# A change to a kernel

A Trainium2 kernel in raw Bass. Each change is traced through the code before it is run; then its result is given, and at the end why.

## The inputs

From the reference program:

~~~python
kernel_name = 'mk_early_fusion_d2_tok_img256_r4_ecc6dc'
~~~

The reference program's inputs, by name, type and shape:

~~~text
x: float32 [8, 1, 1024, 64]
txt: float32 [8, 32, 64]
L0_tok_d_gamma_batched: float32 [1024, 1024]
L0_tok_Wq: float32 [64, 64]
L0_tok_bq: float32 [64]
L0_tok_Wk: float32 [64, 64]
L0_tok_bk: float32 [64]
L0_tok_Wv: float32 [64, 64]
L0_tok_bv: float32 [64]
L0_tok_Wo: float32 [64, 64]
L0_tok_bo: float32 [64]
L0_tok_prelu_a: float32 []
L0_attn_qkv_w: float32 [64, 192]
L0_attn_qkv_b: float32 [192]
L0_attn_proj_w: float32 [64, 64]
L0_attn_proj_b: float32 [64]
L0_attn_rpb_table: float32 [127, 8]
L0_ffn_gate_w: float32 [64, 16]
L0_ffn_gate_b: float32 [16]
L0_ffn_w1: float32 [16, 64, 128]
L0_ffn_b1: float32 [16, 128]
L0_ffn_w2: float32 [16, 128, 64]
L0_ffn_b2: float32 [16, 64]
L0_ffn_gamma: float32 [64]
L0_ffn_beta: float32 [64]
L1_attn_Wq: float32 [64, 64]
L1_attn_Wkv: float32 [128, 64]
L1_attn_Wproj: float32 [64, 64]
L1_attn_bproj: float32 [64]
L1_ffn_ln1_w: float32 [64]
L1_ffn_ln2_w: float32 [64]
L1_ffn_wq: float32 [64, 64]
L1_ffn_wk: float32 [32, 64]
L1_ffn_wv: float32 [32, 64]
L1_ffn_wo: float32 [64, 64]
L1_ffn_router_w: float32 [8, 64]
L1_ffn_w1: float32 [8, 170, 64]
L1_ffn_w2: float32 [8, 64, 170]
L1_ffn_w3: float32 [8, 170, 64]
~~~

## The kernel

This version passes the check below. Parts that the changes do not touch are left out, as marked.

~~~python
from contextlib import ExitStack
import numpy as np
import concourse.bass as bass
from concourse import mybir
F32 = mybir.dt.float32
BF16 = mybir.dt.bfloat16
U32 = mybir.dt.uint32
ALU = mybir.AluOpType
ACT = mybir.ActivationFunctionType
AX = mybir.AxisListType
P = 128
B = 8
TX = 1024
TT = 32
N = TX + TT
C = 64
NT = 9
FULL = 8
# ... lines 19 to 23 left out
class Names:
    def __init__(self, nc, ctx, stage):
        self.nc, self.ctx, self.stage = nc, ctx, stage
    def sb(self, name, shape, dt=F32):
        return self.ctx.enter_context(self.nc.sbuf_tensor(f"{self.stage}_{name}", shape, dt))
    def sems(self, *names):
        made = [self.ctx.enter_context(self.nc.semaphore(f"{self.stage}_{n}")) for n in names]
        self.ctx.callback(self.clear, made)
        return made
    def pool_dma(self, const, n):
        return [const["ctx"].enter_context(self.nc.semaphore(f"{self.stage}_pool_dma{i}")) for i in range(n)]
# ... lines 35 to 44 left out
def build_constants(nc, const):
    with ExitStack() as ctx:
        nm = Names(nc, ctx, "cst")
        zeroed, made = nm.sems("zeroed", "made")
# ... lines 49 to 58 left out
def at_least(eng, sem, value):
    if not isinstance(value, int) or value > 0:
        eng.wait_ge(sem, value)
def by_two(eng, step):
    step(0, 0, True, False)
    with eng.Fori(0, (B - 2) // 2) as it:
        for u in range(2):
            step(it * 2 + (1 + u), (1 + u) % 2, False, False)
    step(B - 1, (B - 1) % 2, False, True)
def two_ahead(eng, step):
    with eng.Fori(0, (B - 2) // 2) as it:
        for u in range(2):
            step(it * 2 + u, u, True)
    for b in range(B - 2, B):
        step(b, b % 2, False)
def arrived(eng, sems, b, par, n=1):
    eng.wait_ge(sems[par], (b // 2 + 1) * 16 * n if isinstance(b, int) else (b - par) * 8 * n + 16 * n)
def token_mix(nc, a, const, ps, h_out):
# ... lines 77 to 80 left out
    ACC, SIDE = (2, 3), (5, 6, 7)
    QK_BANK, V_BANK = (7, 5, 6, 7), 5
    with ExitStack() as ctx:
        nm = Names(nc, ctx, "mix")
# ... lines 85 to 121 left out
        S = dict(zip(names, nm.sems(*names)))
# ... lines 123 to 134 left out
        def _(sp):
# ... lines 136 to 145 left out
            def load(b, par):
                sp.dma_start(x[:, par, :, :], a["x"][bass.ds(b, 1), 0].rearrange("b (t p) c -> p (b t) c", p=P))\
                    .then_inc(x_in[par], 16)
# ... lines 149 to 241 left out
            def step(b, par, first, last):
                for n in range(NS):
                    scores(b, par, n + 2, last)
                    if n % 2:
                        weigh(b, par, n // 2)
                    beside(b, par, first, last, n, end_parts, front_parts)
# ... lines 248 to 303 left out
            def step(b, par, first, last):
                if not first:
                    end(b - 1, 1 - par)
                    end_rows(b - 1, 1 - par)
                if not last:
                    front(b + 1, 1 - par)
# ... lines 310 to 358 left out
            def step(b, par, first, last):
                for n in range(NS):
                    dve.wait_ge(S["s_mm"], b * NS + n + 1)
                    at_least(dve, S["pv_mm"], b * nt + n // 2 - 1)
                    dve.tensor_tensor(g[:, n % 4, :], ps[:, n % 2, :], gamT[:, n // 2, (n % 2) * BANK:(n % 2 + 1) * BANK],
                                      ALU.mult).then_inc(S["g_made"], 1)
                    beside(b, par, first, last, n, end_parts, front_parts)
# ... lines 366 to 380 left out
def ln_scale(dve, stats, var, rstd, sq, sems, k, n):
    var_made, root_made, rstd_made = sems
# ... lines 383 to 385 left out
def heads_prep(nc, a, const, ps, h_in, qt_d, kt_d, v_d, vt_d):
    H, D = 8, 8
    R = 64
    with ExitStack() as ctx:
        nm = Names(nc, ctx, "pre")
        h = nm.sb("h", [P, 2, NT, C])
        bst = nm.sb("bst", [P, NT, 6])
        stats = nm.sb("stats", [P, NT, 2])
        var = nm.sb("var", [P, NT])
        sq = nm.sb("sq", [P, NT])
        rstd = nm.sb("rstd", [P, NT])
        xn = nm.sb("xn", [P, NT, C])
# ... lines 398 to 414 left out
        h_in_s = nm.sems("h_in0", "h_in1")
        v_out = nm.sems("v_out0", "v_out1")
        block = ctx.enter_context(nc.Block())
        h_b = h_in.rearrange("(b n) c -> b n c", n=N)
# ... lines 419 to 421 left out
        def parts(x, m, slot0, n, step=1):
# ... lines 423 to 426 left out
        def _(sp):
# ... lines 428 to 431 left out
            def load(b, par):
                src = h_b[bass.ds(b, 1), :, :]
                sp.dma_start(h[:, par, 0:FULL, :], src[:, 0:TX, :].rearrange("b (t p) c -> p (b t) c", p=P)).then_inc(h_in_s[par], 16)
                for r in (0, TT):
                    sp.dma_start(h[r:r + TT, par, FULL, :], src[:, TX:N, :].rearrange("b n c -> (b n) c")).then_inc(h_in_s[par], 16)
            def step(b, par, ahead):
                if ahead:
                    sp.wait_ge(xn_made, (b + 1) * NT)
                    load(b + 2, par)
                sp.wait_ge(hi_made, (b + 1) * NB)
                sp.wait_ge(vt_made, b + 1)
                for u in range(4):
                    sp.dma_start(v_d[bass.ds(b, 1)].rearrange("b u p (t s d) -> p (b u) t s d", s=2, d=32)[:, u, :, :, :],
                                 v[:, par, :, 2 * u:2 * u + 2, :]).then_inc(v_out[par], 16)
                sp.dma_start(vt_d[bass.ds(b, 1)].rearrange("b p n -> p (b n)"), vt[:, :, :].rearrange("p h d -> p (h d)")).then_inc(vt_out, 16)
                sp.wait_ge(qt_cp, b * 4 + 4)
                sp.wait_ge(tail_cp, b * 2 + 2)
                sp.dma_start(qt_d[bass.ds(b, 1)].rearrange("b u p n -> p (b u) n"), qT[:, :, :]).then_inc(q_out, 16)
                sp.wait_ge(kt_cp, b * 4 + 4)
                sp.dma_start(kt_d[bass.ds(b, 1)].rearrange("b u p n -> p (b u) n"), kT[:, :, :]).then_inc(k_out, 16)
# ... lines 452 to 528 left out
        def _(act):
            act.wait_ge(ones_set, 5)
            def root(b):
                act.wait_ge(var_made, b + 1)
                act.activation(sq[:, :], var[:, :], ACT.Sqrt).then_inc(root_made, 1)
# ... lines 534 to 567 left out
        def _(dve):
# ... lines 569 to 587 left out
            def norm(b, par):
                arrived(dve, h_in_s, b, par, 3)
                for t in range(NT):
                    st = dve.bn_stats(bst[:, t, :], h[:, par, t, :])
# ... lines 592 to 594 left out
                for t in range(NT):
                    st = dve.bn_aggr(stats[:, t, :], bst[:, t, :])
# ... lines 597 to 611 left out
            def step(b, par, first, last):
                if not last:
                    norm(b + 1, 1 - par)
                for m in range(NB):
# ... lines 616 to 619 left out
                    for s, (x, has) in enumerate(((qs, 0), (ks, 1))):
                        if m >= 2:
                            dve.wait_ge(low_made, b * 2 * NB + 2 * (m - 2) + s + 1)
                        got = ps[:, 3 + m, 0:n * 3 * C].rearrange("p (t c) -> p t c", c=3 * C)[:, :, s * C:(s + 1) * C]
# ... lines 624 to 660 left out
def attend(nc, a, const, ps, stage, causal, qt_d, kt_d, v_d, vt_d, o_d, corner=None):
# ... lines 662 to 666 left out
    D = 16 if causal else 8
    DV = D + 1
    groups, maxes = third_groups(causal), max_chunks(causal)
    NG, NC, NM = len(groups), sum(len(g) for _, g in groups), len(maxes)
    RING, MRING = 8, 3
# ... lines 672 to 676 left out
    with ExitStack() as ctx:
        nm = Names(nc, ctx, stage)
# ... lines 679 to 727 left out
        def _(sp):
# ... lines 729 to 731 left out
            def load(it, u):
                bi, pp = pair_of(it, u)
                q_in = qt_d[bi, pp]
                heads = [(qT[:, u, :, :], q_in.rearrange("b w p n -> p (b w) n"))] if causal else \
                    [(qT[s * C:(s + 1) * C, u, s, :], q_in[:, 0, s * C:(s + 1) * C, :].rearrange("b p n -> (b p) n")) for s in range(2)]
                for dst, src in (*heads,
                                 (kT[:, u, :], kt_d[bi, pp].rearrange("b p n -> (b p) n")),
                                 (v[:, u, :, :, :], v_d[bi, pp].rearrange("b p (t s d) -> (b p) t s d", t=NT, s=2)),
                                 (vt[:, u, :, :], vt_d[bi].rearrange("b p (h d) -> (b p) h d", d=32)[:, 2 * pp:2 * pp + 2, :])):
                    sp.dma_start(dst, src).then_inc(loads[u], 16)
# ... lines 742 to 750 left out
        def _(pool):
# ... lines 752 to 761 left out
            def step(it):
                for u in range(U):
                    pool.wait_ge(o_cp, (it * U + u + 1) * 3)
                    for g in range(4):
                        s, par = g // 2, g % 2
                        bi, pp = pair_of(it, u)
                        r = (2 * pp + s) * DV
                        dst = o_d[bi, par, r:r + DV, :].rearrange("b p n -> (b p) n")
                        pool.dma_start(dst, o[32 * g:32 * g + DV, u % 2, :]).then_inc(stored[u % 2], 16)
# ... lines 771 to 775 left out
        def _(pe):
            pe.wait_ge(mask_set if causal else cor_hi, 2 if causal else 3)
            eye = const["eye16"]
            def ring_free(pos, k, last):
                kind, ahead, n = side[pos - MRING]
# ... lines 781 to 814 left out
            def side_step(it, u, pos, last):
                kind, ahead, n = side[pos]
# ... lines 817 to 883 left out
            def step(it, last):
                for u in range(U):
                    for g in range(NG):
                        if u == 0 and g == 0:
                            pe.wait_ge(t_cp, (it * U + 1) * QT)
                            scores(it, 0, 0, last)
                        if g + 1 < NG:
                            scores(it, u, g + 1, last)
                        elif u + 1 < U:
                            pe.wait_ge(t_cp, (it * U + u + 2) * QT)
                            scores(it, u + 1, 0, last)
                        values(it, u, g)
# ... lines 896 to 989 left out
            def step(it, last):
                for u in range(U - 1 if last else U):
                    make(it * U + u + 1, (u + 1) % U)
            make(0, 0)
            body(dve, step)
def project(nc, a, const, ps, stage, heads, D, o_d, w_in_d, bias_d, res_d, h_out, least=None):
    NO = o_d.shape[1]
    DV = D + 1
    HR = heads * DV
    with ExitStack() as ctx:
        nm = Names(nc, ctx, stage)
# ... lines 1001 to 1021 left out
        S = dict(zip(names, nm.sems(*names)))
# ... lines 1023 to 1031 left out
        def _(sp):
# ... lines 1033 to 1037 left out
            def load(b, par):
                at_least(sp, S["sum_made"], b - 1)
                sp.dma_start(o[:, par, :, :], o_d[bass.ds(b, 1)].rearrange("b e r n -> r (b e) n")).then_inc(o_in[par], 16)
            def load_rows(b, par):
                bi = bass.ds(b, 1)
# ... lines 1043 to 1045 left out
            def store(b):
                bi = bass.ds(b, 1)
# ... lines 1048 to 1084 left out
            def step(b, par, first, last):
                rest(b, par)
                if not first:
                    back(b - 1, 1 - par)
                low(b, par)
# ... lines 1090 to 1121 left out
            def step(b, par, first, last):
                front(b, par)
                if not first:
                    back(b - 1, 1 - par)
# ... lines 1126 to 1146 left out
            def step(b, par, first, last):
                hi(b, par)
                if not first:
                    back(b - 1, 1 - par)
                mid(b, par)
# ... lines 1152 to 1160 left out
        def _(dve):
# ... lines 1162 to 1168 left out
            def front(b, par):
                dve.wait_ge(S["ot_mm"], b + 1)
                for i, (t0, t1) in enumerate(SPAN):
                    n = rows(t0)
                    got = ps[0:n, t0 // 7, (t0 % 7) * HR:(t0 % 7 + t1 - t0) * HR].rearrange("p (a d) -> p a d", d=DV)
# ... lines 1174 to 1180 left out
                for i, (t0, t1) in enumerate(SPAN):
                    n = rows(t0)
                    got = ps[0:n, t0 // 7, (t0 % 7) * HR:(t0 % 7 + t1 - t0) * HR].rearrange("p (a d) -> p a d", d=DV)
                    dve.wait_ge(S["rden_made"], b * 3 + i + 1)
                    dve.tensor_tensor(att[0:n, t0:t1, :].rearrange("p t (h d) -> p (t h) d", d=D), got[:, :, 0:D],
                                      rden[0:n, t0:t1, :].rearrange("p t h -> p (t h)").unsqueeze(2)
                                      .broadcast_to([n, (t1 - t0) * heads, D]), ALU.mult).then_inc(S["att_made"], 1)
            def back(b, par):
# ... lines 1189 to 1199 left out
                dve.tensor_tensor(hn[0:TT, FULL, :], ps[0:TT, 6, 0:C], more[0:TT, FULL, :], ALU.add).then_inc(S["hn_made"], 1)
            def step(b, par, first, last):
                if not last:
                    add_parts(b + 1, 1 - par)
                front(b, par)
                if not first:
                    back(b - 1, 1 - par)
            dve.wait_ge(S["wa_made"], 1)
            dve.tensor_tensor(wr[:, :], wf[:, :], wA[:, :], ALU.subtract).then_inc(S["wr_made"], 1)
            dve.wait_ge(S["wb_made"], 1)
            dve.tensor_tensor(wC[C:P, :], wr[C:P, :], wB[C:P, :], ALU.subtract).then_inc(S["wc_made"], 1)
# ... lines 1211 to 1214 left out
MT = 6
# ... lines 1216 to 1218 left out
def moe(nc, a, const, ps, stage, relu, E, h_in, outer, h_out, gate_w, gate_b, norm_w, w1_d, b1_d, w3_d, w2_d, b2_d,
# ... lines 1220 to 1234 left out
    with ExitStack() as ctx:
        nm = Names(nc, ctx, stage)
# ... lines 1237 to 1245 left out
        nw = nm.sb("nw", [P, C])
# ... lines 1247 to 1252 left out
        bst = nm.sb("bst", [P, MT, 6])
        stats = nm.sb("stats", [P, MT, 2])
        var = nm.sb("var", [P, MT])
        sq = nm.sb("sq", [P, MT])
        rstd = nm.sb("rstd", [P, MT])
        sqr = nm.sb("sqr", [P, MT, C])
        xn = nm.sb("xn", [P, 2, MT, C])
# ... lines 1260 to 1298 left out
        S = dict(zip(names, nm.sems(*names)))
        h_sem = nm.sems("h_in0", "h_in1")
        block = ctx.enter_context(nc.Block())
        SIDE = 6
# ... lines 1303 to 1325 left out
        def _(sp):
            for r in (0, C):
                sp.dma_start(wf[r:r + C, 0:hidden], w1_d).then_inc(S["w_in"], 16)
                if not relu:
                    sp.dma_start(wf[r:r + C, hidden:2 * hidden], w3_d).then_inc(S["w_in"], 16)
                sp.dma_start(wf[r:r + C, NW * hidden:WC], gate_w).then_inc(S["w_in"], 16)
            for k in range(2):
                sp.dma_start(h[:, k, :, :], rows_of(h_in, k)).then_inc(h_sem[k], 16)
# ... lines 1334 to 1337 left out
            else:
                sp.dma_start(nw[:, :], norm_w.rearrange("(o c) -> o c", o=1).broadcast_to([P, C])).then_inc(S["vec_in"], 16)
# ... lines 1340 to 1348 left out
            def end_rows(k):
                at_least(sp, S["res_made"], k)
                sp.dma_start(hb[:, :, :], rows_of(h_in if relu else outer, k)).then_inc(S["e_in"], 16)
                if not relu:
                    sp.dma_start(xb[:, :, :], rows_of(h_in, k)).then_inc(S["e_in"], 16)
# ... lines 1354 to 1356 left out
            def step(k, par, first, last):
                if not last and not (isinstance(k, int) and k == MK - 2):
                    sp.wait_ge(S["xn_made"], k + 1)
                    sp.dma_start(h[:, par, :, :], rows_of(h_in, k + 2)).then_inc(h_sem[par], 16)
                end_rows(k)
                if not first:
                    store(k - 1)
# ... lines 1364 to 1371 left out
        def _(pe):
# ... lines 1373 to 1400 left out
            def y_turn(j, par):
                pe.wait_ge(S["y_cp"], j + 1)
                pe.wait_ge(S["wt_cp"], (j + 2) if not (isinstance(j, int) and j == MK - 1) else MK)
# ... lines 1404 to 1456 left out
            def step(k, par, first, last):
                for n in range(NS):
                    up1(k, par, n + 2, last)
                    up2(k, par, n + 1, last)
                    if n % 2:
                        down(k, par, n // 2)
                    beside(k, par, first, last, n, end_parts, route_parts)
# ... lines 1464 to 1476 left out
        def _(act):
            def root(j, par):
                act.wait_ge(S["var_made"], j + 1)
                act.activation(sq[:, :], var[:, :], ACT.Sqrt).then_inc(S["root_made"], 1)
            def hi(j, par):
                act.wait_ge(S["xn_made"], j + 1)
# ... lines 1483 to 1503 left out
            def end_root(j, par):
                act.wait_ge(S["var2_made"], j + 1)
                act.activation(sq2[:, :], var2[:, :], ACT.Sqrt).then_inc(S["root2_made"], 1)
# ... lines 1507 to 1509 left out
            def step(k, par, first, last):
                for n in range(NS):
                    m, r = hr(n // 2), (par * NS + n) % RING
                    act.wait_ge(S["z_mm"], k * NS + n + 1)
                    at_least(act, S["g_made" if relu else "sw_made"], k * NS + n - RING + 1)
                    if relu:
                        act.activation(act1[0:m, r, :], ps[0:m, n % 2, 0:EN], ACT.Relu, bias=b1[0:m, n // 2:n // 2 + 1])\
                            .then_inc(S["act_made"], 1)
                    else:
                        act.activation(act1[0:m, r, :], ps[0:m, n % 2, 0:EN], ACT.Silu).then_inc(S["act_made"], 1)
                    beside(k, par, first, last, n, end_parts, route_parts)
            act.wait_ge(S["w_in"], 16 * 2 * (1 + NW))
# ... lines 1522 to 1532 left out
        def _(dve):
            def made(j, name):
                dve.wait_ge(S[name], j + 1)
            def norm_stats(j, par):
                arrived(dve, h_sem, j, par)
                if relu:
                    for t in range(MT):
                        st = dve.bn_stats(bst[:, t, :], h[:, par, t, :])
                    st.then_inc(S["st_made"], 1)
# ... lines 1542 to 1544 left out
                    for t in range(MT):
                        st = dve.bn_aggr(stats[:, t, :], bst[:, t, :])
                    st.then_inc(S["agg_made"], 1)
                    made(j, "agg_made")
                    dve.tensor_scalar(var[:, :], stats[:, :, 1], LN_EPS, None, ALU.add).then_inc(S["var_made"], 1)
                else:
                    dve.tensor_tensor(sqr[:, :, :], h[:, par, :, :], h[:, par, :, :], ALU.mult).then_inc(S["st_made"], 1)
                    made(j, "st_made")
                    dve.tensor_reduce(stats[:, :, 0], sqr[:, :, :], AX.X, ALU.add).then_inc(S["agg_made"], 1)
                    made(j, "agg_made")
                    dve.tensor_scalar(var[:, :], stats[:, :, 0], 1.0 / C, RMS_EPS, ALU.mult, ALU.add)\
                        .then_inc(S["var_made"], 1)
            def norm(j, par):
                made(j, "root_made")
                dve.reciprocal(rstd[:, :], sq[:, :]).then_inc(S["rstd_made"], 1)
                made(j, "rstd_made")
                for t in range(MT):
                    if relu:
                        st = dve.tensor_scalar(xn[:, par, t, :], h[:, par, t, :], stats[:, t, 0:1], rstd[:, t:t + 1],
                                               ALU.subtract, ALU.mult)
                    else:
                        st = dve.scalar_tensor_tensor(xn[:, par, t, :], h[:, par, t, :], rstd[:, t:t + 1], nw[:, :],
                                                      ALU.mult, ALU.mult)
                st.then_inc(S["xn_made"], 1)
            def rest_(j, par):
                made(j, "hi_made")
                dve.tensor_tensor(rest[:, :, :], xn[:, par, :, :], xs[:, :, 0, :], ALU.subtract).then_inc(S["rest_made"], 1)
            def low(j, par):
                made(j, "mid_made")
                dve.tensor_tensor(xs[:, :, 2, :], rest[:, :, :], xs[:, :, 1, :], ALU.subtract).then_inc(S["low_made"], 1)
            def top_(j, par):
                made(j, "lg_mm")
                got = ps[:, SIDE, 0:MT * E].rearrange("p (t e) -> p t e", e=E)
# ... lines 1578 to 1580 left out
                else:
                    dve.tensor_copy(lg[:, :, :], got).then_inc(S["lg_made"], 1)
                made(j, "lg_made")
                apart(dve, const)
                for t in range(MT):
                    st = dve.max(m8[:, t, :], lg[:, t, :])
                st.then_inc(S["max_made"], 1)
# ... lines 1588 to 1590 left out
                for t in range(MT):
                    st = dve.max_index(i8[:, t, :], m8[:, t, :], lg[:, t, :])
                st.then_inc(S["share_made"], 1)
            def share(j, par):
# ... lines 1595 to 1601 left out
                for i in range(2):
                    st = dve.tensor_tensor(eq[:, i, :, :], iota[:, :].unsqueeze(1).broadcast_to([P, MT, E]),
# ... lines 1604 to 1619 left out
                done(dve.tensor_tensor(wt[:, :, :], top[:, :, :], tot[:, 4, :].unsqueeze(2).broadcast_to([P, MT, E]),
                                       ALU.mult))
                at_least(dve, S["wt_mm"], j)
                dve.tensor_copy(stk[:, :, 0, :], wt[:, :, :]).then_inc(S["stk_made"], 1)
                dve.wait_ge(S["stk_made"], j * 3 + 1)
                done(dve.tensor_tensor(wrest[:, :, :], wt[:, :, :], stk[:, :, 0, :], ALU.subtract))
                dve.tensor_copy(stk[:, :, 1, :], wrest[:, :, :]).then_inc(S["stk_made"], 1)
                dve.wait_ge(S["stk_made"], j * 3 + 2)
                dve.tensor_tensor(stk[:, :, 2, :], wrest[:, :, :], stk[:, :, 1, :], ALU.subtract).then_inc(S["stk_made"], 1)
            SHARES = 9 if relu else 13
            def add(j, par):
                dve.wait_ge(S["e_in"], (j + 1) * NEND)
                made(j, "yt_mm")
                x = xn[:, par, :, :] if relu else xb[:, :, :]
# ... lines 1634 to 1636 left out
                made(j, "add_made")
                if relu:
                    for t in range(MT):
                        st = dve.bn_stats(bst2[:, t, :], y1[:, t, :])
                    st.then_inc(S["end_made"], 1)
                    dve.wait_ge(S["end_made"], j * 6 + 1)
                    apart(dve, const)
                    for t in range(MT):
                        st = dve.bn_aggr(stats2[:, t, :], bst2[:, t, :])
                    st.then_inc(S["end_made"], 1)
                    dve.wait_ge(S["end_made"], j * 6 + 2)
                    dve.tensor_scalar(var2[:, :], stats2[:, :, 1], LN_EPS, None, ALU.add).then_inc(S["var2_made"], 1)
            def end(j, par):
                if relu:
                    made(j, "root2_made")
                    dve.reciprocal(rstd2[:, :], sq2[:, :]).then_inc(S["end_made"], 1)
                    dve.wait_ge(S["end_made"], j * 6 + 3)
                    for t in range(MT):
                        st = dve.tensor_scalar(ln[:, 0, t, :], y1[:, t, :], stats2[:, t, 0:1], rstd2[:, t:t + 1],
                                               ALU.subtract, ALU.mult)
                    st.then_inc(S["end_made"], 1)
                    for i, op in ((0, ALU.mult), (1, ALU.add)):
# ... lines 1659 to 1663 left out
                at_least(dve, S["stored"], j * 16)
                dve.tensor_tensor(res[:, :, :], src, hb[:, :, :], ALU.add).then_inc(S["res_made"], 1)
            end_parts = (("add", add), ("end", end))
            route_parts = (("stats", norm_stats), ("norm", norm), ("rest", rest_), ("low", low), ("top", top_),
                           ("share", share))
            def step(k, par, first, last):
                for n in range(NS):
                    m, r = hr(n // 2), (par * NS + n) % RING
                    src = act1[0:m, r, :]
                    dve.wait_ge(S["act_made"], k * NS + n + 1)
                    dve.wait_ge(S["wb_mm"], k * NS + n + 1)
                    if not relu:
                        dve.tensor_tensor(sw[0:m, r, :], src, ps[0:m, 4 + n % 2, 0:EN], ALU.mult).then_inc(S["sw_made"], 1)
                        dve.wait_ge(S["sw_made"], k * NS + n + 1)
                        dve.wait_ge(S["z3_mm"], k * NS + n + 1)
                        src = sw[0:m, r, :]
                    at_least(dve, S["acc_mm"], k * NH + n // 2 - 1)
                    dve.tensor_tensor(g[0:m, r, :], src, ps[0:m, (4 if relu else 2) + n % 2, 0:EN], ALU.mult)\
                        .then_inc(S["g_made"], 1)
                    beside(k, par, first, last, n, end_parts, route_parts)
            dve.wait_ge(S["wa_made"], 1)
            dve.tensor_tensor(wr[:, :], wf[:, :], wA[:, :], ALU.subtract).then_inc(S["wr_made"], 1)
# ... lines 1686 to 1688 left out
            dve.tensor_tensor(wC[C:P, :], wr[C:P, :], wB[C:P, :], ALU.subtract).then_inc(S["wc_made"], 1)
# ... lines 1690 to 1694 left out
            if relu:
                for x in range(3):
# ... lines 1697 to 1700 left out
                    if x < 2:
                        dve.tensor_tensor(b2[:, (x + 1) % 2, :], b2[:, x % 2, :], b2s[:, x, :], ALU.subtract)\
# ... lines 1703 to 1705 left out
                part(MK - 1, (MK - 1) % 2)
def linear_attn(nc, a, const, ps, h_in, o_d):
    H, D = 8, 8
# ... lines 1709 to 1715 stand in the diff
        sq = nm.sb("sq", [P, NT])
        rstd = nm.sb("rstd", [P, NT])
        xn = nm.sb("xn", [P, NT, C])
# ... lines 1719 to 1725 left out
        qneg = nm.sb("qneg", [C, N])
        qexp = nm.sb("qexp", [C, N])
        qf = nm.sb("qf", [C, N])
# ... lines 1729 to 1739 stand in the diff
        @block.sync
        def _(sp):
            sp.dma_start(wq[:, :], a["L1_attn_WqT"]).then_inc(S["w_in"], 16)
# ... lines 1743 to 1756 stand in the diff
                pool.dma_start(o_d[bass.ds(b, 1), 0].rearrange("b r n -> (b r) n"), o[:, :]).then_inc(S["stored"], 16)
            pool.wait_ge(S["stored"], 16 * B)
        @block.tensor
        def _(pe):
            pe.wait_ge(S["w_in"], 48)
            pe.wait_ge(S["ones_set"], 1)
            with pe.Fori(0, B) as b:
                pe.wait_ge(S["xt_cp"], b * 3)
                for t in range(NT):
                    pe.wait_ge(S["xn_made"], b * NT + t + 1)
                    apart(pe, const)
                    mm = pe.transpose(ps[0:C, t // 4, (t % 4) * P:(t % 4) * P + rows(t)], xn[0:rows(t), t, :],
                                      const["eye"][0:rows(t), 0:rows(t)])
                    if t % 4 == 3 or t == NT - 1:
                        mm.then_inc(S["xt_mm"], 1)
                pe.wait_ge(S["kf_made"], b * 3)
                for t in range(NT):
                    pe.wait_ge(S["xt_cp"], b * 3 + t // 4 + 1)
                    if t == FULL:
# ... lines 1776 to 1780 left out
                pe.wait_ge(S["o_cp"], b * 3)
# ... lines 1782 to 1792 left out
                for j in range(3):
                    pe.wait_ge(S["qf_made"], b * 3 + j + 1)
                    pe.matmul(ps[0:H * DV, j, 0:TH], cb[:, :, :].rearrange("c h d -> c (h d)"), qf[:, j * TH:(j + 1) * TH],
# ... lines 1796 to 1809 stand in the diff
                    act.wait_ge(S["kneg_made"], b * 3 + c + 1)
                    act.activation(va[0:n, t0:t1, 0:C],
# ... lines 1812 to 1816 left out
                    act.activation(qexp[:, j * TH:(j + 1) * TH], qneg[:, j * TH:(j + 1) * TH], ACT.Exp).then_inc(S["qexp_made"], 1)
                act.wait_ge(S["stored"], b * 16)
# ... lines 1819 to 1832 stand in the diff
                for t in range(NT):
                    st = dve.bn_aggr(stats[:, t, :], bst[:, t, :])
                st.then_inc(S["agg_made"], 1)
# ... lines 1836 to 1844 stand in the diff
                    k = ps[0:n, 3 + c, 0:(t1 - t0) * P].rearrange("p (t c) -> p t c", c=P)[:, :, 0:C]
                    dve.tensor_scalar(kneg[0:n, t0:t1, :], k, 0.0, None, ALU.min).then_inc(S["kneg_made"], 1)
# ... lines 1847 to 1851 left out
                for c, (t0, t1) in enumerate(TILES):
# ... lines 1853 to 1861 left out
                made(b, "cx_mm")
                dve.tensor_tensor(cb[:, :, 0:D], ps[0:C, 6, 0:C].rearrange("c (h d) -> c h d", d=D), block_of[:, :, 0:D],
# ... lines 1864 to 1881 stand in the diff
        nw = nm.sb("nw", [P, C])
        xT = nm.sb("xT", [C, NPAD])
# ... lines 1884 to 1893 left out
        ks = nm.sb("ks", [P, NT, HK, P], BF16)
        qT = nm.sb("qT", [P, HQ, N], BF16)
# ... lines 1896 to 1907 stand in the diff
        TILES = [(0, 4), (4, 8), (8, 9)]
        def slots(x, slot0, n, step=1):
# ... lines 1910 to 1912 left out
        def _(sp):
            for dst, src in ((w[:, :], a["L1_ffn_wqkvT"]), (nw[:, :], a["L1_ffn_ln1_w"].rearrange("(o c) -> o c", o=1)
                                                            .broadcast_to([P, C])),
# ... lines 1916 to 1948 stand in the diff
                    pool.dma_start(v_d[bi, k].rearrange("b p (t s d) -> (b p) t s d", s=2, d=32), v[:, k, :, :, :])\
# ... lines 1950 to 1957 stand in the diff
            pe.wait_ge(S["w_scaled"], 1)
            with pe.Fori(0, B) as b:
                pe.wait_ge(S["tail_cp"], b * 2)
                pe.wait_ge(S["k_cp"], b * HK)
                for t in range(NT):
                    pe.wait_ge(S["xn_made"], b * NT + t + 1)
                    apart(pe, const)
                    mm = pe.transpose(ps[0:C, t // 4, (t % 4) * P:(t % 4 + 1) * P], xn[:, t, :], const["eye"][:, :])
                    if t % 4 == 3 or t == NT - 1:
                        mm.then_inc(S["xt_mm"], 1)
# ... lines 1968 to 1975 left out
                for c in range(HR + 1):
                    if c < HR:
                        src, i = (qs, c) if c < HQ else (ks, c - HQ)
                        bank = ps[:, c, :].bitcast(BF16)
                        for t in range(FULL):
                            mm = pe.transpose(bank[:, t * P:(t + 1) * P], src[:, t, i, :], const["eye16"][:, :])
                    else:
                        bank = ps[:, c, :].bitcast(BF16)
                        for i in range(HR):
                            src, j = (qs, i) if i < HQ else (ks, i - HQ)
                            mm = pe.transpose(bank[:, i * TT:(i + 1) * TT], src[0:TT, FULL, j, :], const["eye16"][0:TT, 0:TT])
# ... lines 1987 to 2001 stand in the diff
                    act.wait_ge(S["r_made"], b * 6 + 2 * c + 2)
                    got = ps[:, 3 + c, 0:(t1 - t0) * P].rearrange("p (t c) -> p t c", c=P)
                    for k in range(HK):
                        act.activation(v[:, k, t0:t1, :, 0:D],
                                       got[:, :, 96 + k * D:96 + (k + 1) * D].unsqueeze(2).broadcast_to([P, t1 - t0, 2, D]),
                                       ACT.Identity).then_inc(S["v_made"], 1)
                for s in range(2):
                    for k in range(HK):
                        act.activation(vt[s * TT:(s + 1) * TT, k, s, 0:D],
                                       ps[s * TT:(s + 1) * TT, 5, 96 + k * D:96 + (k + 1) * D], ACT.Identity)\
# ... lines 2012 to 2016 left out
                for i, (x, y, slot, step, n) in enumerate(((qs, dq, 3, 1, NT * HQ), (ks, dk, 2, 2, NT * HK))):
                    act.wait_ge(S["rest_made"], b * 2 + i + 1)
                    act.activation(slots(x, slot, 2, step), y[:, :, :].unsqueeze(2).broadcast_to([P, n, 2, D]), ACT.Identity)\
                        .then_inc(S["mid_made"], 1)
                act.wait_ge(S["k_out"], b * 16)
# ... lines 2022 to 2027 stand in the diff
                dve.wait_ge(S[name], k + 1)
            dve.memset(vt[:, :, :, :], 0.0).then_inc(S["zeroed"], 1)
            dve.wait_ge(S["zeroed"], 5)
            for s in range(2):
                dve.memset(vt[s * TT:(s + 1) * TT, :, s, D:D + 1], 1.0)
# ... lines 2033 to 2042 stand in the diff
                for t in range(NT):
                    st = dve.bn_aggr(stats[:, t, :], bst[:, t, :])
                st.then_inc(S["agg_made"], 1)
                made(b, "agg_made")
                dve.tensor_scalar(var[:, 0, :], stats[:, :, 1], LN_EPS, None, ALU.add).then_inc(S["var_made"], 1)
# ... lines 2048 to 2069 stand in the diff
                    dve.wait_ge(S["qkv_mm"], b * 3 + c + 1)
                    got = ps[:, 3 + c, 0:n * P].rearrange("p (t c) -> p t c", c=P)[:, :, 0:HR * D]\
                        .rearrange("p t (h d) -> p t h d", d=D)
                    dve.tensor_tensor(straight[:, t0:t1, :, :], got, cos[:, t0:t1, :].unsqueeze(2)
                                      .broadcast_to([P, n, HR, D]), ALU.mult).then_inc(S["st_rope"], 1)
                    for lo, hi in ((0, half), (half, 0)):
                        dve.tensor_tensor(turned[:, t0:t1, :, lo:lo + half], got[:, :, :, hi:hi + half],
                                          sin[:, t0:t1, lo:lo + half].unsqueeze(2).broadcast_to([P, n, HR, half]), ALU.mult)\
                            .then_inc(S["tu_rope"], 1)
                    dve.wait_ge(S["st_rope"], b * 3 + c + 1)
                    dve.wait_ge(S["tu_rope"], b * 6 + 2 * c + 2)
# ... lines 2081 to 2086 stand in the diff
                    dve.tensor_tensor(y[:, :, :], flat[i], slots(x, slot, 1)[:, :, 0, :], ALU.subtract)\
                        .then_inc(S["rest_made"], 1)
                for i, (x, y, has, slot) in enumerate(((qs, dq, 3, 5), (ks, dk, 2, 0))):
                    dve.wait_ge(S["mid_made"], b * 2 + i + 1)
                    dve.tensor_tensor(slots(x, slot, 1)[:, :, 0, :], y[:, :, :], slots(x, has, 1)[:, :, 0, :], ALU.subtract)\
                        .then_inc(S["low_made"], 1)
                dve.wait_ge(S["q_out"], b * 16)
                for c in range(HQ):
                    dve.wait_ge(S["qt_mm"], b * (HR + 1) + c + 1)
                    dve.tensor_copy(qT[:, c, 0:TX], ps[:, c, :].bitcast(BF16)).then_inc(S["q_cp"], 1)
                dve.wait_ge(S["qt_mm"], (b + 1) * (HR + 1))
                dve.wait_ge(S["k_out"], b * 16)
# ... lines 2099 to 2104 stand in the diff
    emb = np.concatenate([f, f], axis=-1)
    cos, sin = np.cos(emb).astype(np.float32), np.sin(emb).astype(np.float32)
    sin[:, :d // 2] *= -1
    out = np.zeros((2, NT * P, d), np.float32)
    out[0, :n], out[1, :n] = cos, sin
    out[:, n:n + TT] = out[:, TX:n]
# ... lines 2111 to 2151 left out
def program(nc, a, out, stages=(0, 1, 2, 3, 4, 5), taps=False):
    with ExitStack() as ctx:
        ps = ctx.enter_context(nc.psum_tensor("ps", [P, 8, BANK], F32))
        const = {
            "eye": ctx.enter_context(nc.sbuf_tensor("eye", [P, P], F32)),
            "eye16": ctx.enter_context(nc.sbuf_tensor("eye16", [P, P], BF16)),
            "ctx": ctx,
            "passed": ctx.enter_context(nc.semaphore("passed")),
# ... lines 2160 to 2211 left out
~~~

## The check

Each version is built for the chip and then run in the instruction-level simulator with its race detector on. The run must end, and the outputs must be finite and agree with the reference within bounds. A version can fail by a data race, a semaphore race, a deadlock, NaN or inf, wrong values, a read of memory that it has not written, or a refusal by the build. The simulator fills memory that was never written with NaN and refuses most reads of bytes that still belong to an earlier tile.

## Change 1, to the kernel above

~~~diff
--- before.py
+++ after.py
@@ -1709,7 +1709,7 @@
     DV = D + 1
     with ExitStack() as ctx:
         nm = Names(nc, ctx, "lin")
-        h = nm.sb("h", [P, NT, C])
+        h = nm.sb("h", [P, 2, NT, C])
         bst = nm.sb("bst", [P, NT, 6])
         stats = nm.sb("stats", [P, NT, 2])
         var = nm.sb("var", [P, NT])
@@ -1729,11 +1729,12 @@
         block_of = nm.sb("block_of", [C, H, DV])
         cb = nm.sb("cb", [C, H, DV])
         o = nm.sb("o", [H * DV, N])
-        names = ("w_in", "zeroed", "ones_set", "h_in", "st_made", "agg_made", "var_made", "root_made", "rstd_made",
+        names = ("w_in", "zeroed", "ones_set", "st_made", "agg_made", "var_made", "root_made", "rstd_made",
                  "xn_made", "xt_mm", "xt_cp", "kv_mm", "q_mm", "kneg_made", "qneg_made", "kexp_made", "qexp_made",
                  "kf_made", "qf_made", "va_made", "cx_mm", "cb_made", "o_mm", "o_cp", )
         S = dict(zip(names, nm.sems(*names)))
         S.update(zip(("stored",), nm.pool_dma(const, 1)))
+        h_sem = nm.sems("h_in0", "h_in1")
         block = ctx.enter_context(nc.Block())
         h_b = h_in.rearrange("(b n) c -> b n c", n=N)
         TILES = [(0, 4), (4, 8), (8, 9)]
@@ -1743,14 +1744,20 @@
             sp.dma_start(wkv[:, :], a["L1_attn_WkvT"]).then_inc(S["w_in"], 16)
             sp.dma_start(block_of[:, :, :], a["block_of"]).then_inc(S["w_in"], 16)
             sp.wait_ge(S["zeroed"], 1)
-            with sp.Fori(0, B) as b:
-                sp.wait_ge(S["xn_made"], b * NT)
+            def load(b, par):
                 bi = bass.ds(b, 1)
-                sp.dma_start(h[:, 0:FULL, :], h_b[bi, 0:TX, :].rearrange("b (t p) c -> p (b t) c", p=P)).then_inc(S["h_in"], 16)
-                sp.dma_start(h[0:TT, FULL, :], h_b[bi, TX:N, :].rearrange("b n c -> (b n) c")).then_inc(S["h_in"], 16)
+                sp.dma_start(h[:, par, 0:FULL, :], h_b[bi, 0:TX, :].rearrange("b (t p) c -> p (b t) c", p=P)).then_inc(h_sem[par], 16)
+                sp.dma_start(h[0:TT, par, FULL, :], h_b[bi, TX:N, :].rearrange("b n c -> (b n) c")).then_inc(h_sem[par], 16)
+            def step(b, par, ahead):
+                if ahead:
+                    sp.wait_ge(S["xn_made"], (b + 1) * NT)
+                    load(b + 2, par)
+            load(0, 0)
+            load(1, 1)
+            two_ahead(sp, step)
         @block.gpsimd
         def _(pool):
-            pool.memset(h[:, FULL, :], 0.0).then_inc(S["zeroed"], 1)
+            pool.memset(h[:, :, FULL, :], 0.0).then_inc(S["zeroed"], 1)
             pool.memset(va[:, :, C:C + 1], 1.0).then_inc(S["ones_set"], 1)
             with pool.Fori(0, B) as b:
                 pool.wait_ge(S["o_cp"], b * 3 + 3)
@@ -1796,14 +1803,17 @@
                               start=True, stop=True).then_inc(S["o_mm"], 1)
         @block.scalar
         def _(act):
-            with act.Fori(0, B) as b:
+            def root(b):
                 act.wait_ge(S["var_made"], b + 1)
                 act.activation(sq[:, :], var[:, :], ACT.Sqrt).then_inc(S["root_made"], 1)
+            def step(b, par, first, last):
                 act.wait_ge(S["q_mm"], b * 3)
                 for c in range(3):
                     n = min(4 * P, N - 4 * c * P)
                     act.wait_ge(S["xt_mm"], b * 3 + c + 1)
                     act.activation(xT[:, 4 * c * P:4 * c * P + n], ps[0:C, c, 0:n], ACT.Identity).then_inc(S["xt_cp"], 1)
+                if not last:
+                    root(b + 1)
                 act.wait_ge(S["cx_mm"], b)
                 for c, (t0, t1) in enumerate(TILES):
                     n = rows(t0)
@@ -1819,14 +1829,16 @@
                 for j in range(3):
                     act.wait_ge(S["o_mm"], b * 3 + j + 1)
                     act.activation(o[:, j * TH:(j + 1) * TH], ps[0:H * DV, j, 0:TH], ACT.Identity).then_inc(S["o_cp"], 1)
+            root(0)
+            by_two(act, step)
         @block.vector
         def _(dve):
             def made(k, name):
                 dve.wait_ge(S[name], k + 1)
-            with dve.Fori(0, B) as b:
-                dve.wait_ge(S["h_in"], b * 32 + 32)
+            def norm(b, par):
+                arrived(dve, h_sem, b, par, 2)
                 for t in range(NT):
-                    st = dve.bn_stats(bst[:, t, :], h[:, t, :])
+                    st = dve.bn_stats(bst[:, t, :], h[:, par, t, :])
                 st.then_inc(S["st_made"], 1)
                 made(b, "st_made")
                 apart(dve, const)
@@ -1836,9 +1848,13 @@
                 made(b, "agg_made")
                 ln_scale(dve, stats, var, rstd, sq, (S["var_made"], S["root_made"], S["rstd_made"]), b, NT)
                 made(b, "rstd_made")
+                at_least(dve, S["xt_mm"], b * 3)
                 for t in range(NT):
-                    dve.tensor_scalar(xn[:, t, :], h[:, t, :], stats[:, t, 0:1], rstd[:, t:t + 1], ALU.subtract,
+                    dve.tensor_scalar(xn[:, t, :], h[:, par, t, :], stats[:, t, 0:1], rstd[:, t:t + 1], ALU.subtract,
                                       ALU.mult).then_inc(S["xn_made"], 1)
+            def step(b, par, first, last):
+                if not last:
+                    norm(b + 1, 1 - par)
                 for c, (t0, t1) in enumerate(TILES):
                     n = rows(t0)
                     dve.wait_ge(S["kv_mm"], b * 3 + c + 1)
@@ -1864,18 +1880,20 @@
                                   ALU.mult).then_inc(S["cb_made"], 1)
                 dve.tensor_tensor(cb[:, :, D], ps[0:C, 6, C:C + 1].broadcast_to([C, H]), block_of[:, :, D], ALU.mult)\
                     .then_inc(S["cb_made"], 1)
+            norm(0, 0)
+            by_two(dve, step)
 def causal_prep(nc, a, const, ps, h_in, u_d, qt_d, kt_d, v_d, vt_d):
     HQ, HK, D = 4, 2, 16
     HR = HQ + HK
     with ExitStack() as ctx:
         nm = Names(nc, ctx, "cpr")
-        h = nm.sb("h", [P, NT, C])
+        h = nm.sb("h", [P, 2, NT, C])
         bst = nm.sb("bst", [P, NT, 6])
         stats = nm.sb("stats", [P, NT, 2])
         var = nm.sb("var", [P, 2, NT])
         sq = nm.sb("sq", [P, 2, NT])
         rstd = nm.sb("rstd", [P, 2, NT])
-        u = nm.sb("u", [P, NT, C])
+        u = nm.sb("u", [P, 2, NT, C])
         usq = nm.sb("usq", [P, NT, C])
         ssq = nm.sb("ssq", [P, NT])
         xn = nm.sb("xn", [P, NT, C])
@@ -1896,12 +1914,13 @@
         kT = nm.sb("kT", [P, HK, N], BF16)
         v = nm.sb("v", [P, HK, NT, 2, 32])
         vt = nm.sb("vt", [64, HK, 2, 32])
-        names = ("w_in", "w_scaled", "zeroed", "ones_set", "h_in", "st_made", "agg_made", "var_made", "root_made",
+        names = ("w_in", "w_scaled", "zeroed", "ones_set", "st_made", "agg_made", "var_made", "root_made",
                  "rstd_made", "u_made", "usq_made", "ssq_made", "var2_made", "root2_made", "rstd2_made", "xn_made",
                  "xt_mm", "xt_cp", "qkv_mm", "st_rope", "tu_rope", "r_made", "v_made", "vt_made", "hi_made", "rest_made",
                  "mid_made", "low_made", "qt_mm", "q_cp", "k_cp", "tail_cp", "q_out", "k_out", )
         S = dict(zip(names, nm.sems(*names)))
-        S.update(zip(("u_out", "v_out"), nm.pool_dma(const, 2)))
+        S["v_out"], *u_out = nm.pool_dma(const, 3)
+        h_sem = nm.sems("h_in0", "h_in1")
         block = ctx.enter_context(nc.Block())
         h_b = h_in.rearrange("(b n) c -> b n c", n=N)
         u_b = u_d.rearrange("(b n) c -> b n c", n=N)
@@ -1916,33 +1935,40 @@
                              (cos[:, :, :], a["rope_cos"]), (sin[:, :, :], a["rope_sin"])):
                 sp.dma_start(dst, src).then_inc(S["w_in"], 16)
             sp.wait_ge(S["zeroed"], 5)
-            with sp.Fori(0, B) as b:
-                sp.wait_ge(S["u_made"], b * NT)
+            def load(b, par):
                 bi = bass.ds(b, 1)
-                sp.dma_start(h[:, 0:FULL, :], h_b[bi, 0:TX, :].rearrange("b (t p) c -> p (b t) c", p=P)).then_inc(S["h_in"], 16)
+                sp.dma_start(h[:, par, 0:FULL, :], h_b[bi, 0:TX, :].rearrange("b (t p) c -> p (b t) c", p=P)).then_inc(h_sem[par], 16)
                 for r in (0, TT):
-                    sp.dma_start(h[r:r + TT, FULL, :], h_b[bi, TX:N, :].rearrange("b n c -> (b n) c")).then_inc(S["h_in"], 16)
+                    sp.dma_start(h[r:r + TT, par, FULL, :], h_b[bi, TX:N, :].rearrange("b n c -> (b n) c")).then_inc(h_sem[par], 16)
+            def step(b, par, ahead):
+                bi = bass.ds(b, 1)
+                if ahead:
+                    sp.wait_ge(S["u_made"], (b + 1) * NT)
+                    load(b + 2, par)
                 sp.wait_ge(S["q_cp"], b * HQ + HQ)
                 sp.wait_ge(S["tail_cp"], b * 2 + 2)
                 sp.dma_start(qt_d[bi].rearrange("b u w p n -> p (b u w) n"), qT[:, :, :]).then_inc(S["q_out"], 16)
                 sp.wait_ge(S["k_cp"], b * HK + HK)
                 sp.dma_start(kt_d[bi].rearrange("b u p n -> p (b u) n"), kT[:, :, :]).then_inc(S["k_out"], 16)
+            load(0, 0)
+            load(1, 1)
+            two_ahead(sp, step)
             sp.wait_ge(S["q_out"], 16 * B)
             sp.wait_ge(S["k_out"], 16 * B)
         @block.gpsimd
         def _(pool):
-            pool.memset(h[:, FULL, :], 0.0).then_inc(S["zeroed"], 1)
+            pool.memset(h[:, :, FULL, :], 0.0).then_inc(S["zeroed"], 1)
             pool.memset(qs[:, :, :, :], 0.0).then_inc(S["zeroed"], 1)
             pool.memset(ks[:, :, :, :], 0.0).then_inc(S["zeroed"], 1)
             pool.memset(v[:, :, :, :, :], 0.0).then_inc(S["zeroed"], 1)
             pool.wait_ge(S["zeroed"], 5)
             pool.memset(v[:, :, :, :, D:D + 1], 1.0).then_inc(S["ones_set"], 1)
             pool.memset(ks[:, :, :, 6 * D:6 * D + 3], 1.0).then_inc(S["ones_set"], 1)
-            with pool.Fori(0, B) as b:
+            def step(b, par, first, last):
                 bi = bass.ds(b, 1)
                 pool.wait_ge(S["u_made"], b * NT + NT)
-                pool.dma_start(u_b[bi, 0:TX, :].rearrange("b (t p) c -> p (b t) c", p=P), u[:, 0:FULL, :]).then_inc(S["u_out"], 16)
-                pool.dma_start(u_b[bi, TX:N, :].rearrange("b n c -> (b n) c"), u[0:TT, FULL, :]).then_inc(S["u_out"], 16)
+                pool.dma_start(u_b[bi, 0:TX, :].rearrange("b (t p) c -> p (b t) c", p=P), u[:, par, 0:FULL, :]).then_inc(u_out[par], 16)
+                pool.dma_start(u_b[bi, TX:N, :].rearrange("b n c -> (b n) c"), u[0:TT, par, FULL, :]).then_inc(u_out[par], 16)
                 pool.wait_ge(S["vt_made"], b * 4 + 4)
                 pool.wait_ge(S["v_made"], b * 6 + 6)
                 for k in range(HK):
@@ -1950,8 +1976,10 @@
                         .then_inc(S["v_out"], 16)
                 pool.dma_start(vt_d[bi].rearrange("b p n -> (b p) n"), vt[:, :, :, :].rearrange("p k s d -> p (k s d)"))\
                     .then_inc(S["v_out"], 16)
+            by_two(pool, step)
             pool.wait_ge(S["v_out"], 16 * 3 * B)
-            pool.wait_ge(S["u_out"], 16 * 2 * B)
+            for x in u_out:
+                pool.wait_ge(x, 16 * B)
         @block.tensor
         def _(pe):
             pe.wait_ge(S["w_in"], 64)
@@ -1987,15 +2015,17 @@
                     mm.then_inc(S["qt_mm"], 1)
         @block.scalar
         def _(act):
-            with act.Fori(0, B) as b:
-                act.wait_ge(S["var_made"], b + 1)
-                act.activation(sq[:, 0, :], var[:, 0, :], ACT.Sqrt).then_inc(S["root_made"], 1)
-                act.wait_ge(S["var2_made"], b + 1)
-                act.activation(sq[:, 1, :], var[:, 1, :], ACT.Sqrt).then_inc(S["root2_made"], 1)
+            def roots(b):
+                for i, (got, made) in enumerate((("var_made", "root_made"), ("var2_made", "root2_made"))):
+                    act.wait_ge(S[got], b + 1)
+                    act.activation(sq[:, i, :], var[:, i, :], ACT.Sqrt).then_inc(S[made], 1)
+            def step(b, par, first, last):
                 for c in range(3):
                     n = min(4, NT - 4 * c) * P
                     act.wait_ge(S["xt_mm"], b * 3 + c + 1)
                     act.activation(xT[:, 4 * c * P:4 * c * P + n], ps[0:C, c, 0:n], ACT.Identity).then_inc(S["xt_cp"], 1)
+                if not last:
+                    roots(b + 1)
                 act.wait_ge(S["v_out"], b * 16 * 3)
                 act.wait_ge(S["qt_mm"], b * (HR + 1))
                 for c, (t0, t1) in enumerate(TILES):
@@ -2022,6 +2052,8 @@
                 for c in range(HQ, HR):
                     act.wait_ge(S["qt_mm"], b * (HR + 1) + c + 1)
                     act.activation(kT[:, c - HQ, 0:TX], ps[:, c, :].bitcast(BF16), ACT.Identity).then_inc(S["k_cp"], 1)
+            roots(0)
+            by_two(act, step)
         @block.vector
         def _(dve):
             def made(k, name):
@@ -2033,10 +2065,10 @@
             dve.wait_ge(S["w_in"], 64)
             dve.tensor_scalar(w[:, 0:C], w[:, 0:C], 0.25, None, ALU.mult).then_inc(S["w_scaled"], 1)
             dve.wait_ge(S["ones_set"], 2)
-            with dve.Fori(0, B) as b:
-                dve.wait_ge(S["h_in"], b * 48 + 48)
+            def norm1(b, par):
+                arrived(dve, h_sem, b, par, 3)
                 for t in range(NT):
-                    st = dve.bn_stats(bst[:, t, :], h[:, t, :])
+                    st = dve.bn_stats(bst[:, t, :], h[:, par, t, :])
                 st.then_inc(S["st_made"], 1)
                 made(b, "st_made")
                 apart(dve, const)
@@ -2048,22 +2080,28 @@
                 made(b, "root_made")
                 dve.reciprocal(rstd[:, 0, :], sq[:, 0, :]).then_inc(S["rstd_made"], 1)
                 made(b, "rstd_made")
-                dve.wait_ge(S["u_out"], b * 32)
+                if not (isinstance(b, int) and b < 2):
+                    dve.wait_ge(u_out[par], (b - par) * 16)
                 for t in range(NT):
-                    dve.tensor_scalar(u[:, t, :], h[:, t, :], stats[:, t, 0:1], rstd[:, 0, t:t + 1], ALU.subtract,
+                    dve.tensor_scalar(u[:, par, t, :], h[:, par, t, :], stats[:, t, 0:1], rstd[:, 0, t:t + 1], ALU.subtract,
                                       ALU.mult).then_inc(S["u_made"], 1)
                 dve.wait_ge(S["u_made"], b * NT + NT)
-                dve.tensor_tensor(usq[:, :, :], u[:, :, :], u[:, :, :], ALU.mult).then_inc(S["usq_made"], 1)
+                dve.tensor_tensor(usq[:, :, :], u[:, par, :, :], u[:, par, :, :], ALU.mult).then_inc(S["usq_made"], 1)
                 made(b, "usq_made")
                 dve.tensor_reduce(ssq[:, :], usq[:, :, :], AX.X, ALU.add).then_inc(S["ssq_made"], 1)
                 made(b, "ssq_made")
                 dve.tensor_scalar(var[:, 1, :], ssq[:, :], 1.0 / C, RMS_EPS, ALU.mult, ALU.add).then_inc(S["var2_made"], 1)
+            def norm2(b, par):
                 made(b, "root2_made")
                 dve.reciprocal(rstd[:, 1, :], sq[:, 1, :]).then_inc(S["rstd2_made"], 1)
                 made(b, "rstd2_made")
+                at_least(dve, S["xt_mm"], b * 3)
                 for t in range(NT):
-                    dve.scalar_tensor_tensor(xn[:, t, :], u[:, t, :], rstd[:, 1, t:t + 1], nw[:, :], ALU.mult, ALU.mult)\
+                    dve.scalar_tensor_tensor(xn[:, t, :], u[:, par, t, :], rstd[:, 1, t:t + 1], nw[:, :], ALU.mult, ALU.mult)\
                         .then_inc(S["xn_made"], 1)
+            def step(b, par, first, last):
+                if not last:
+                    norm1(b + 1, 1 - par)
                 half = D // 2
                 for c, (t0, t1) in enumerate(TILES):
                     n = t1 - t0
@@ -2081,6 +2119,8 @@
                     for x, h0, h1 in ((rq, 0, HQ), (rk, HQ, HR)):
                         dve.tensor_tensor(x[:, t0:t1, :, :], straight[:, t0:t1, h0:h1, :], turned[:, t0:t1, h0:h1, :],
                                           ALU.add).then_inc(S["r_made"], 1)
+                if not last:
+                    norm2(b + 1, 1 - par)
                 flat = [x[:, :, :, :].rearrange("p t h d -> p (t h) d") for x in (rq, rk)]
                 for i, (x, y, slot) in enumerate(((qs, dq, 0), (ks, dk, 1))):
                     dve.wait_ge(S["hi_made"], b * 2 + i + 1)
@@ -2099,6 +2139,9 @@
                 for x, h0, h1 in ((qT, 0, HQ), (kT, HQ, HR)):
                     dve.tensor_copy(x[:, :, TX:N], ps[:, HR, :].bitcast(BF16)[:, h0 * TT:h1 * TT]
                                     .rearrange("p (u n) -> p u n", n=TT)).then_inc(S["tail_cp"], 1)
+            norm1(0, 0)
+            norm2(0, 0)
+            by_two(dve, step)
 def _rope(n, d):
     inv = 1.0 / 10000.0 ** (np.arange(0, d, 2, dtype=np.float32) / d)
     f = np.outer(np.arange(n, dtype=np.float32), inv)
~~~

### Trace

1. Hunks in order.
 - linear_attn: `h` gains a dimension of 2; `h_in` leaves the names; `h_sem` has two semaphores.
 - sp: `load`, `step`, `two_ahead`. Pool: the memset covers both halves of slot FULL.
 - act: `root` is hoisted one batch ahead, after the three `xt_cp` copies, under `by_two`.
 - dve: `norm(b, par)` runs one batch ahead, with a new `at_least(dve, S["xt_mm"], b * 3)`.
 - causal_prep: `h` and `u` double; `u_out` becomes a pair from `pool_dma(const, 3)`; sp, pool, act and dve are restructured, with `norm1`/`norm2` ahead.

2. linear_attn loads. `load(0,0)` and `load(1,1)` put 2 × 16 on each `h_sem`. `arrived(..., 2)` waits for (b//2+1)·32 in the int form: b=0 gives 32, b=1 gives 32, b=7 gives 128. In the register form with par 1, b=3 gives (3−1)·16+32 = 64, which matches two loads of parity 1. Could a load for b+2 be in flight with load b on one semaphore? `load(b+2)` follows `xn_made >= (b+1)*NT`, which the vector engine reaches only after the full wait for b, so no mixing occurs. It also follows the last reads of h[par] by the `tensor_scalar` calls. The `bn_stats` reads precede them through `st_made`. `two_ahead` runs b=0..5 with loads 2..7, then b=6,7 with nothing. All eight batches are loaded.

3. The memset covers `h[:, :, FULL, :]`, and sp waits `zeroed >= 1` before any load. Partitions 32..127 of slot FULL stay zero in both halves, so `bn_stats` reads written bytes. The DMAs rewrite rows 0..31 only.

4. linear_attn semaphore clearing. `nm.sems` registers `clear`, and `h_sem` is made before the Block, so it is treated like the names. The body of `clear` is left out; heads_prep and moe make `h_in0/h_in1` the same way. The loads' final increments are awaited by the vector engine's `arrived` for b=6 and b=7. The sp queue itself ends without a wait, as it did before; the data is known landed through the vector engine, inside the block.

5. linear_attn dve/act/pe cycle. Trip b on dve: norm(b+1), then kv consumption for b. norm(b+1) needs `root_made` b+2, from act's root(b+1), which comes after act's three `xt_cp` of b. Those need `xt_mm` b, which needs `xn_made` of b, done in norm(b). Act's `q_mm >= b*3` needs pe's q matmuls of b−1, which dve has already waited for before trip b. The new `xt_mm >= (b+1)*3` in norm(b+1) needs pe's nine transposes of b, gated by `xt_cp >= b*3`. That is also earlier. No cycle for b=0, 1, 6; at b=7 both guards skip.

6. Does pe, at batch b+1, now start its transposes early into banks 0..2 while earlier users read them? Pe is in order, and it gets there only after issuing the o matmuls of b into banks `ps[0:H*DV, j]`, j=0..2. The o copies by act raise `o_cp`. Previously the transposes of b+1 waited on `xn_made` of b+1, and norm(b+1) came after dve's `cb_made` only; nothing in it waited on `o_cp` except through `var_made` → act's root(b+1), which followed act's `o_cp` copies in program order. So the old code had this chain: `xn_made`(b+1) ← `root_made`(b+1) ← act after its o copies of b. In the new code root(b+1) precedes those copies.

7. Follow that chain with b=0. Pe issues o matmuls j=0..2 into banks 0,1,2. Next trip, b=1: `pe.wait_ge(S["xt_cp"], 3)` is long met; `xn_made >= 10` is met early. `apart` is a helper whose body is left out. Then `pe.transpose(ps[0:C, 0, 0:128], ...)` writes bank 0. Act at that time may be executing `activation(o[:, 0:TH], ps[0:H * DV, 0, 0:TH])`, waiting on `o_mm >= 1`. The only `o_cp` wait on pe printed is `pe.wait_ge(S["o_cp"], b * 3)`, which stands after the k/v loop, later than the transposes. At b=1 it asks for 3, yet the transposes into the same banks have already been issued. H*DV = 72 partitions and C = 64 partitions: both cover quadrants 0 and 1.

8. Does any other printed pe wait ahead of the transposes imply `o_cp` of b−1? The waits are `xt_cp >= 3b`, which act raised before its o copies of b−1, and `xn_made`. For b=1, t=0: norm(1) on dve waits `h_sem`, `st_made`, `agg_made`, `root_made >= 2`, `rstd_made`, and `xt_mm >= 3`. `root_made >= 2` comes from act in trip 0 before its exps and copies. None reaches `o_cp` 1..3. Pe's own waits before the o matmuls (`qf_made >= 3`, `cb_made`) order it behind the exps, not behind the copies. Act's copies come last in the trip.

9. Timing. After the third o matmul pe goes straight to transposes of batch 1, whose xn is ready. Bank 0 is being read by act for j=0, with a 352-column activation, N/3 = 352 columns, while matmul j=1 runs. Act must also wait `stored >= b*16` before o copies; for trip 1, `stored >= 16` involves a DMA of batch 0, so lag grows and pe could overwrite banks 0..2 before act reads. The read of `ps[.., j]` by act and the transpose write have no ordering in that direction. The PSUM page of the Trainium skill says two engines on one bank and quadrant at once raise a collision, and that the banks must be semaphore-guarded; here no semaphore guards it.

10. causal_prep, the same question. Transposes write banks 0..2 at b+1. Their guards are `tail_cp >= b*2` and `k_cp >= b*HK`, printed ahead of the transposes, and `tail_cp` follows all q copies on dve. These guards close it there.

11. The rest of causal_prep. `u_out[par]`: per batch 32; for b=2 the register wait is (2−0)·16 = 32, b=3 (3−1)·16 = 32, b=7 (7−1)·16 = 96, three stores of parity 1. The end wait is 16·8 = 128 = 4·32. `arrived` with 3: 48 per load. `var[:,1]` is rewritten by norm1(b+1) after roots(b) gave `root2_made`, awaited in norm2(b). Act's roots(b+1) wait `var2_made`, from norm1(b+1), which needs only `root_made`; dve reaches it at the head of trip b. No cycle. `u[par]` is read by norm2 before norm1(b+2) in queue order, with `rstd2_made` and later waits between. The load at `u_made >= (b+1)*NT` frees h[par].

12. Weighing: step 7 stands as the finding. With `xn` of b+1 prepared early, pe's transposes write banks 0..2 while act still has unordered reads of the o matmul results there. No printed wait separates them: `o_cp` is asked for only after the transposes. The forecast is a data race on PSUM in linear_attn; corrupted values would be its consequence. The doubled buffers, counts and causal_prep close.

Verdict before the run: it fails with a data race (chance of passing: 6 in 100).

### Result

The version failed with a data race.

~~~text
PsumBankConflict: PSUM bank conflict (core 0): Activation READ(ps) and the earlier PE WRITE(ps) both use PSUM bank 0, partitions 0-31, and nothing orders them: the earlier instruction is PE instruction #10518 and engine Activation is only synchronized with PE instructions through #10512.
Prior Instruction I-15776 :  PE Matmult out=[dt.float32@ps_set+384:[[4096, 64], [1, 128]]] in=[dt.float32@eye_set:[[128, 128], [1, 128]], dt.float32@lin_xn_set+192:[[576, 128], [1, 64]]] start_tensor_calc=True stop_tensor_calc=True is_transpose=True tile_size=(128, 64) tile_position=(0, 0)  update:S[lin_xt_mm]++1
Current Instruction I-15904 : ACT Activation wait:S[lin_o_mm]>=1 out=[dt.float32@lin_o_set:[[1056, 72], [1, 352]]] in=[dt.float32@ps_set:[[4096, 72], [1, 352]], 0, 1, 0] func=ActivationFunctionType.Identity  update:S[lin_o_cp]++1
~~~

## Trying a fix

Step 7 found it. PE's batch-1 transpose into `ps_set+384`, tile 3 in bank 0, precedes Activation's 352-column read, which waits only `lin_o_mm` >= 1 and is synchronized through PE #10512, not #10518. PE needs `o_cp` at `b * 3` before the transposes.

~~~diff
--- before.py
+++ after.py
@@ -1770,4 +1770,5 @@
             with pe.Fori(0, B) as b:
                 pe.wait_ge(S["xt_cp"], b * 3)
+                pe.wait_ge(S["o_cp"], b * 3)
                 for t in range(NT):
                     pe.wait_ge(S["xn_made"], b * NT + t + 1)
~~~

All three output copies of batch b−1 now precede the transposes of b. They need only o matmuls already issued and the earlier store, while `root(b)` stands before them on act, so no cycle arises; at b = 0 the count is zero. causal_prep already waits for `tail_cp` and `k_cp`. The remaining risk is an ordering in left-out lines, or a fault in causal_prep that this stop hid; both look small. Chance of passing: 88 in 100.

The patched version passed the check.

The pass confirms that the added wait removes the reported conflict in the simulator; the patched version was not run on a chip. It cures the fault and gives up overlap of a batch's transposes with the previous batch's output copies. The later `o_cp` wait is now redundant. "They need only o matmuls already issued and the earlier store" is too narrow: in act's order the copies also follow the `kneg_made` waits.

## Why change 1 failed

The PSUM page of the Trainium skill guards by bank and 32-partition quadrant, so disjoint columns do not help. Before the change, act's program order protected these lines: the Sqrt for batch b+1 followed the copies of b, and `xn_made` depended on it. On a chip, overlapping accesses would do harm: the page states a collision error and wrong reads. Transposes t=0 to 2 could also overwrite the copy's own columns.

The trace in hindsight. The forecast of the trace was right. Steps 6 to 8 decided it: the removed order through `root_made`, and the late `o_cp` wait. Step 11 is false in "which needs only `root_made`": `norm1` also waits on `h_sem` through `arrived`, on its own semaphores, and from b=2 on `u_out[par]`. Its no-cycle finding still fits the passing run. Step 8 cites a PE wait on `cb_made` that is not printed. Of banks 0 to 2, the message confirms the conflict in bank 0 and does not name the other two; the pass of the patched version agrees with the closures of causal_prep and the doubled buffers in the simulator.

To carry over. When a change moves an engine's early-stage work ahead of its last PSUM copies, check whether the program order removed was the only thing keeping the next trip's PE writes out of the banks and quadrants those copies read.
